# A change to a kernel

A Trainium2 kernel in Tile for eight cores. Each change is traced through the code before it is run; then its result is given, and at the end why.

## The inputs

From the reference program:

~~~python
kernel_name = 'mk_early_fusion_d1_tok_img768_r4_190a8d'
~~~

The reference program's inputs, by name, type and shape, before any split over the cores:

~~~text
x: bfloat16 [32, 3, 96, 96]
txt: bfloat16 [32, 128, 192]
L0_tok_W: bfloat16 [192, 768]
L0_tok_b: bfloat16 [192]
L0_tok_cls_tok: bfloat16 [1, 1, 192]
L0_tok_pos_emb: bfloat16 [1, 37, 192]
L0_attn_W_qkv: bfloat16 [192, 4608]
L0_attn_b_qkv: bfloat16 [4608]
L0_attn_W_proj: bfloat16 [1536, 192]
L0_attn_b_proj: bfloat16 [192]
L0_ffn_gate_w: bfloat16 [8, 192]
L0_ffn_w13: bfloat16 [8, 1024, 192]
L0_ffn_w2: bfloat16 [8, 192, 512]
L0_ffn_norm_w: bfloat16 [8, 192]
~~~

## The kernel

This version passes the check below.

~~~python
import contextlib
import ml_dtypes
import numpy as np
import concourse.bass as bass
import concourse.tile as tile
from concourse import mybir
F32 = mybir.dt.float32
F16 = mybir.dt.float16
BF16 = mybir.dt.bfloat16
AF = mybir.ActivationFunctionType
ALU = mybir.AluOpType
AX = mybir.AxisListType
PSUM = bass.MemoryType.PSUM
DRAM = bass.MemoryType.DRAM
D = 192
T = 165
NI = 37
NX = 128
CAP = 1650.0
ROWS = 8 * T
RSC = float(1.0 / np.sqrt(np.float32(192.0)))
HOLD = 4
def input_shard_spec():
    c8 = ("core_a", "core_b", "hbm")
    return {
        "x": (c8, None, None, None),
        "txt": (c8, None, None),
        "L0_ffn_w13": (c8, None, None),
        "L0_ffn_w2": (c8, None, None),
        "L0_ffn_norm_w": (c8, None),
    }
def kernel(tc, ins, outs):
    nc = tc.nc
    out = outs[0]
    groups = [list(range(8))]
    k = np.arange(128)[:, None]
    m = np.arange(128)[None, :]
    one = np.ones((128, 128))
    selm = np.zeros((128, 4 * NI))
    for c in range(4 * NI):
        selm[c % NI, c] = 1.0
        selm[NI if c % NI == 0 else NI + 1, c] = 1.0
    pmv = np.tile(np.concatenate([np.ones(8), np.zeros(8)])[None, :], (128, 1))
    cst_np = np.concatenate([k == m, k < m, one, (k < NI) * one, (k < 2 * NI) * one, (m >= NI) * one, (m >= 2 * NI) * one,
                             selm, pmv], axis=1).astype(np.float16)
    NCST = cst_np.shape[1]
    cst_d = nc.inline_tensor(cst_np, name="cst16")
    idb_d = nc.inline_tensor(np.eye(128).astype(ml_dtypes.bfloat16), name="cstid")
    with contextlib.ExitStack() as st:
        sm = st.enter_context(tc.tile_pool(name="small", bufs=4))
        cp = st.enter_context(tc.tile_pool(name="const", bufs=1))
        dr = st.enter_context(tc.tile_pool(name="dram", bufs=1, space=DRAM))
        pbig = st.enter_context(tc.tile_pool(name="pbig", bufs=3, space=PSUM))
        pe_ = st.enter_context(tc.tile_pool(name="pe", bufs=2, space=PSUM))
        stw = st.enter_context(contextlib.ExitStack())
        w1 = stw.enter_context(tc.tile_pool(name="work1", bufs=1))
        wk = stw.enter_context(tc.tile_pool(name="work", bufs=2))
        stp = stw.enter_context(contextlib.ExitStack())
        pro = stp.enter_context(tc.tile_pool(name="pro", bufs=1, side="right"))
        def big():
            return pbig.tile([128, 1024], F32, name="big")
        warm = cp.tile([128, 512], BF16, name="warm")
        nc.vector.memset(warm[:], 0.0)
        idb = cp.tile([128, 128], BF16, name="idb")
        nc.sync.dma_start(out=idb[:], in_=idb_d[:, :])
        xs = pro.tile([96, 12, 96], BF16, name="w13d")
        nc.scalar.dma_start(out=xs[:], in_=ins["x"].rearrange("b c y w -> y (b c) w"))
        tokw = pro.tile([128, 1536], BF16, name="w13s")[0:96, :].rearrange("p (i f) -> p i f", i=2)
        nc.sync.dma_start(out=tokw, in_=ins["L0_tok_W"].rearrange("(i e) f -> e i f", e=96))
        txt = pro.tile([NX, 4, D], BF16, name="txt")
        nc.scalar.dma_start(out=txt[:], in_=ins["txt"].rearrange("b t d -> t b d"))
        W = ins["L0_attn_W_qkv"]
        bq = ins["L0_attn_b_qkv"][:].unsqueeze(0)
        wA = [w1.tile([128, 1536], BF16, name=f"wA{c}") for c in range(3)]
        wB = [w1.tile([128, 1536], BF16, name=f"wB{c}") for c in range(3)]
        def wload(c):
            s_ = slice(c * 1536, (c + 1) * 1536)
            nc.sync.dma_start(out=wB[c][0:64, :], in_=W[128:192, s_])
            nc.sync.dma_start(out=wA[c][:], in_=W[0:128, s_])
            nc.gpsimd.dma_start(out=wB[c][127:128, :], in_=bq[:, s_])
        tab = pro.tile([NI + 2, D], BF16, name="tab")
        nc.sync.dma_start(out=tab[0:NI, :], in_=ins["L0_tok_pos_emb"][0])
        nc.scalar.dma_start(out=tab[NI:NI + 1, :], in_=ins["L0_tok_cls_tok"][0])
        nc.scalar.dma_start(out=tab[NI + 1:NI + 2, :], in_=ins["L0_tok_b"][:].unsqueeze(0))
        cst = cp.tile([128, NCST], F16, name="cst")
        nc.sync.dma_start(out=cst[:], in_=cst_d[:, :])
        wload(2)
        wload(0)
        wload(1)
        bproj = w1.tile([128, D], BF16, name="bproj")
        nc.sync.dma_start(out=bproj[:], in_=ins["L0_attn_b_proj"][:].unsqueeze(0).to_broadcast([128, D]))
        w2s = pro.tile([96, 2, 512], BF16, name="w2s")
        nc.sync.dma_start(out=w2s[:], in_=ins["L0_ffn_w2"][0].rearrange("(a p) h -> p a h", p=96))
        nwa = pro.tile([128, 2], BF16, name="nwa")
        nw = ins["L0_ffn_norm_w"][0].unsqueeze(1)
        nc.gpsimd.dma_start(out=nwa[:, 0:1], in_=nw[0:128, :])
        nc.gpsimd.dma_start(out=nwa[0:64, 1:2], in_=nw[128:192, :])
        nc.gpsimd.dma_start(out=nwa[64:128, 1:2], in_=nw[128:192, :])
        gate8 = pro.tile([8, D], BF16, name="gate8")
        nc.gpsimd.dma_start(out=gate8[:], in_=ins["L0_ffn_gate_w"][:, :])
        mhalf = cp.tile([128, 4], F32, name="mhalf")
        nc.vector.memset(mhalf[:], -0.5)
        ebase = cp.tile([128, 4], F32, name="ebase")
        nc.vector.memset(ebase[:], float(np.e))
        pT = w1.tile([96, 2368], BF16, name="pT")[0:48, :].rearrange("p (a b) -> p a b", a=16)
        nc.vector.memset(pT[:, :, 0:4 * NI:NI], 0.0)
        mv1 = cp.tile([128, 6, 2], F32, name="mv1")
        nc.vector.memset(mv1[:], 1.0)
        mv2 = cp.tile([128, 6, 2], F32, name="mv2")
        nc.vector.memset(mv2[:], 1.0)
        a16s = []
        for i in range(2):
            t_ = w1.tile([83, 4, 166], F16, name=f"a16_{i}")
            nc.vector.memset(t_[:, :, 165:166], 0.0)
            a16s.append(t_)
        zT = [cp.tile([128, 3, n_], F16, name=f"zT{n_}") for n_ in (512, 256)]
        nc.gpsimd.memset(zT[0][:, :, 495:512], 0.0)
        nc.gpsimd.memset(zT[1][:, :, 165:256], 0.0)
        idn = cst[:, 0:128]
        selb = pro.tile([NI + 2, 4 * NI], BF16, name="selb")
        nc.vector.tensor_copy(selb[:], cst[0:NI + 2, 896:896 + 4 * NI])
        def cm_(i, rows, cols):
            return cst[0:rows, i * 128:i * 128 + cols]
        ntok = [NX] * 4 + [3 * NI, NI]
        st.enter_context(tc.manual_schedule(engines={mybir.EngineType.PE, mybir.EngineType.Activation, mybir.EngineType.DVE}))
        wps = big()
        for _ in range(11):
            nc.tensor.matmul(wps[:, 0:512], warm[:, 0:128], warm[:], start=True, stop=True)
        tr = pro.tile([96, 2, 16, 3, 16], BF16, name="ew1")
        wt = w1.tile([96, 16, D], BF16, name="wp")[0:48]
        xr = pro.tile([96, 4, 6, 48], BF16, name="ew0")
        for b in range(4):
            nc.vector.tensor_copy(xr[:, b].rearrange("y g (c p) -> y g c p", c=3), xs[:, 3 * b:3 * b + 3, :].rearrange("y c (g p) -> y g c p", g=6))
        for i in range(2):
            nc.vector.tensor_copy(tr[:, i], tokw[:, i, :].rearrange("e (c py px) -> e py c px", c=3, py=16))
        def xflip(b, eng):
            pp = pe_.tile([48, 6, 96], BF16, name="pE")
            for gx in range(6):
                nc.tensor.transpose(pp[:, gx, :], xr[:, b, gx, :], idb[0:96, 0:96])
            o0 = b * NI + 1
            eng(pT[:, :, o0:o0 + 36].rearrange("p py (gy gx) -> p py gy gx", gx=6),
                pp[:].rearrange("p gx (gy py) -> p py gy gx", py=16))
        xflip(0, nc.scalar.copy)
        xflip(1, nc.vector.tensor_copy)
        xflip(2, nc.scalar.copy)
        for i in range(2):
            pp = pbig.tile([48, 16, 128], BF16, name="big")
            for py in range(16):
                nc.tensor.transpose(pp[:, py, 0:96], tr[:, i, py].rearrange("e c px -> e (c px)"), idb[0:96, 0:96])
            nc.vector.tensor_copy(wt[:, 0:8, i * 96:(i + 1) * 96], pp[:, 0:8, 0:96])
            nc.scalar.copy(wt[:, 8:16, i * 96:(i + 1) * 96], pp[:, 8:16, 0:96])
        hsrc = [txt[:, b, :] for b in range(4)] + [None, None]
        def tokens(i):
            nt = ntok[4 + i]
            c0 = 3 * NI * i
            po = big()
            for c in range(16):
                nc.tensor.matmul(po[0:nt, 0:D], pT[:, c, c0:c0 + nt], wt[:, c, :], start=(c == 0), stop=False)
            nc.tensor.matmul(po[0:nt, 0:D], selb[:, c0:c0 + nt], tab[:], start=False, stop=True)
            h_ = pro.tile([128, D], F32, name=f"himg{i}")
            nc.scalar.copy(h_[0:nt, :], po[0:nt, 0:D])
            hsrc[4 + i] = h_
        def stats(h, nt, mv):
            bs = sm.tile([128, 6], F32, name="bs")
            nc.vector.bn_stats(bs[0:nt, :], h[0:nt, :])
            nc.vector.bn_aggr(mv[0:nt, :], bs[0:nt, :])
        def rsq(dst, src):
            t_ = sm.tile([128, 4], F32, name="lnt")
            n_ = dst.shape[1]
            nc.gpsimd.tensor_scalar(t_[:, 0:n_], src, 1e-5, None, op0=ALU.add)
            nc.gpsimd.tensor_tensor(dst, t_[:, 0:n_], mhalf[:, 0:n_], op=ALU.pow)
        def hilo(v32, nt, hl):
            nc.scalar.activation(hl[0:nt, 0:192], v32[0:nt, :], AF.Identity)
            nc.vector.tensor_sub(hl[0:nt, 192:256], v32[0:nt, 128:192], hl[0:nt, 128:192])
            nc.vector.tensor_sub(hl[0:nt, 256:384], v32[0:nt, 0:128], hl[0:nt, 0:128])
        def transp(hl, nt):
            pp = pbig.tile([128, 3, 128], F16, name="big")
            for c in range(3):
                nc.tensor.transpose(pp[:, c, 0:nt], hl[0:nt, c * 128:(c + 1) * 128], cm_(0, nt, nt))
            return pp
        hnT = [w1.tile([128, 3, T], F16, name=f"hnT{b}") for b in range(4)]
        hnI = w1.tile([128, 2, 4 * NI], F16, name="hnI")
        hres = [None] * 6
        hls = {}
        def ln1a(i):
            nt = ntok[i]
            h = hsrc[i]
            hn = wk.tile([128, D], F32, name="hn")
            nc.vector.tensor_scalar(hn[0:nt, :], h[0:nt, :], mv1[0:nt, i, 0:1], rs1[i][0:nt, :], op0=ALU.subtract, op1=ALU.mult)
            hl = wk.tile([128, 384], F16, name="hl")
            hilo(hn, nt, hl)
            nc.vector.memset(hl[0:nt, 255:256], 1.0)
            hls[i] = hl
        def ln1b(i):
            nt = ntok[i]
            pp = transp(hls[i], nt)
            if i < 4:
                nc.scalar.copy(hnT[i][:, :, NI:T], pp[:, :, 0:nt])
            else:
                c0 = (i - 4) * 3 * NI
                nc.scalar.copy(hnI[:, :, c0:c0 + nt], pp[:, 0:2, 0:nt])
                for bl in range(nt // NI):
                    nc.vector.tensor_copy(hnT[(i - 4) * 3 + bl][:, :, 0:NI], pp[:, :, bl * NI:(bl + 1) * NI])
        def residual(i):
            nt = ntok[i]
            hr = cp.tile([128, D], F32, name=f"hres{i}")
            nc.gpsimd.tensor_tensor(hr[0:nt, :], hsrc[i][0:nt, :], bproj[0:nt, :], op=ALU.add)
            hres[i] = hr
        rs1t = cp.tile([128, 6], F32, name="rs1t")
        rs1 = [rs1t[:, i:i + 1] for i in range(6)]
        wp = w1.tile([96, 16, D], BF16, name="wp")
        nc.sync.dma_start(out=wp[:], in_=ins["L0_attn_W_proj"].rearrange("(a p) d -> p a d", p=96))
        w13s = pro.tile([128, 8, D], BF16, name="w13s")
        nc.sync.dma_start(out=w13s[:], in_=ins["L0_ffn_w13"][0].rearrange("(a p) d -> p a d", p=128))
        wpair = [None] * 2
        def dup(c):
            nc.vector.tensor_copy(wB[c][64:127, :], wB[c][0:63, :])
            if c < 2:
                wpair[c] = []
                for i, w_ in enumerate((wA[c], wB[c])):
                    t_ = w1.tile([128, 4, 2, 64], BF16, name=f"wbp{c}{i}")
                    nc.vector.tensor_copy(t_[:].rearrange("p s g d -> p g s d"),
                                          w_[:].rearrange("p (g s d) -> p g s d", g=2, s=4)[:, :, :, 128:192])
                    wpair[c].append(t_)
        vd = [dr.tile([T, 1536], F16, name=f"vd{b}") for b in range(4)]
        vsbs = {}
        def vproj(i, hfs=(0, 1)):
            nt = ntok[i]
            if hfs[0] == 0:
                vsbs[i] = w1.tile([128, 1536], F16, name="vsb")
            vsb = vsbs[i]
            for hf in hfs:
                pv = big()
                for c in range(2):
                    for kt in range(2):
                        lw = hnI[:, kt, (i - 4) * 3 * NI:(i - 4) * 3 * NI + nt] if i >= 4 else hnT[i][:, kt, NI:T]
                        c0 = (hf * 2 + c) * 384
                        nc.tensor.matmul(pv[0:nt, c * 512:c * 512 + 384], lw, (wA, wB)[kt][2][:, c0:c0 + 384], start=(kt == 0), stop=(kt == 1))
                eng = nc.scalar.copy if hf else nc.vector.tensor_copy
                eng(vsb[0:nt, hf * 768:(hf + 1) * 768].rearrange("p (a b) -> p a b", a=2),
                    pv[0:nt, :].rearrange("p (a b) -> p a b", a=2)[:, :, 0:384])
            if hfs[-1] == 0:
                return
            if i < 4:
                nc.sync.dma_start(out=vd[i][NI:T, :], in_=vsb[0:nt, :])
            else:
                for bl in range(nt // NI):
                    nc.sync.dma_start(out=vd[(i - 4) * 3 + bl][0:NI, :], in_=vsb[bl * NI:(bl + 1) * NI, :])
        vt = [None] * 4
        def vload(b):
            rows = vd[b][:].rearrange("t (s d) -> (t s) d", d=D).rearrange("(h r) d -> r h d", r=T)
            v0 = wk.tile([83, 8, D], F16, name="v0")
            v1 = wk.tile([82, 8, D], F16, name="v1")
            nc.sync.dma_start(out=v0[:], in_=rows[0:83])
            nc.sync.dma_start(out=v1[:], in_=rows[83:165])
            vt[b] = (v0, v1)
        def v4(ap, g):
            return ap.rearrange("p (t s) -> p t s", s=8)[:, :, g * 4:g * 4 + 4]
        def qkproj(b, res):
            rhs_h = [hnT[b][:, kt, :] for kt in range(3)]
            qa = [wk.tile([128, ROWS], F16, name=f"qa{i}") for i in range(2)]
            qb = wk.tile([128, ROWS], F16, name="qb")
            ka = [wk.tile([128, ROWS], F16, name=f"ka{i}") for i in range(2)]
            kb = wk.tile([128, ROWS], F16, name="kb")
            res.extend([(qa[0], ka[0]), (qa[0], ka[1]), (qa[1], ka[0]), (qb, kb)])
            pend = []
            def flush():
                for f_ in pend:
                    f_()
                pend.clear()
            def lo_op(out_, pin, hi_):
                pend.append(lambda: nc.vector.tensor_sub(out_, pin, hi_))
            def chunk_a(which, g):
                dst = (qa, ka)[which]
                wk3 = (wA[which], wB[which], wA[which])
                ps = big()
                p4 = ps[:].rearrange("p (s t) -> p s t", s=4)
                for s4 in range(4):
                    c0 = (g * 4 + s4) * D
                    for kt in range(3):
                        nc.tensor.matmul(p4[:, s4, 0:T], wk3[kt][:, c0:c0 + 128], rhs_h[kt], start=(kt == 0), stop=(kt == 2))
                pin = p4[:, :, 0:T].rearrange("p s t -> p t s")
                nc.scalar.activation(v4(dst[0][:], g), pin, AF.Identity)
                flush()
                lo_op(v4(dst[1][:], g), pin, v4(dst[0][:], g))
            def chunk_b(which):
                ps = big()
                p4 = ps[:].rearrange("p (s t) -> p s t", s=4)
                for s4 in range(4):
                    for kt in range(3):
                        lw = wpair[which][kt % 2][:, s4].rearrange("p g d -> p (g d)")
                        nc.tensor.matmul(p4[:, s4, 0:T], lw, rhs_h[kt], start=(kt == 0), stop=(kt == 2))
                hi = (qb, kb)[which]
                flush()
                for g in range(2):
                    pin = p4[g * 64:(g + 1) * 64, :, 0:T].rearrange("p s t -> p t s")
                    (nc.vector.tensor_copy if which and g else nc.scalar.copy)(v4(hi[0:64, :], g), pin)
                    if which == 0:
                        lo_op(v4(qb[64:128, :], g), pin, v4(hi[0:64, :], g))
                if which == 1:
                    nc.gpsimd.tensor_copy(kb[64:128, :], kb[0:64, :])
            chunk_b(1)
            yield
            chunk_a(1, 0)
            yield
            chunk_a(1, 1)
            yield
            chunk_b(0)
            yield
            chunk_a(0, 0)
            yield
            chunk_a(0, 1)
            yield
            flush()
        oT = [None] * 4
        oI = w1.tile([96, 2, 3, 8 * NI], F16, name="oI")
        last_exp = [None]
        class Unit:
            def __init__(self, b, hp, pairs):
                self.b, self.hp, self.pairs = b, hp, pairs
                self.a16 = a16s[hp % 2]
                self.nm = sm.tile([83, 4], F32, name="nm")
                self.ss = sm.tile([83, 4], F32, name="ss")
            def energy(self, ih):
                h = self.hp * 2 + ih
                nm, a16 = self.nm, self.a16
                pE = pe_.tile([83, 2, T], F32, name="pE")
                for j in range(2):
                    q0 = h * T + j * 82
                    for n_, (q_, k_) in enumerate(self.pairs):
                        nc.tensor.matmul(pE[:, j, :], q_[:, q0:q0 + 83], k_[:, h * T:(h + 1) * T], start=(n_ == 0), stop=(n_ == 3))
                nc.vector.tensor_reduce(nm[:, 2 * ih:2 * ih + 2], pE[:], axis=AX.X, op=ALU.max, negate=True)
                for j in range(2):
                    u = 2 * ih + j
                    nc.scalar.activation(a16[:, u, 0:T], pE[:, j, :], AF.Exp, bias=nm[:, u:u + 1], accum_out=self.ss[:, u:u + 1])
            def diag(self):
                rr = sm.tile([83, 4], F32, name="rr")
                nc.vector.reciprocal(rr[:], self.ss[:])
                self.dg = wk.tile([83, 4, 83], F16, name="dg")
                nc.vector.tensor_tensor(self.dg[:], cm_(0, 83, 83).unsqueeze(1).to_broadcast([83, 4, 83]), rr[:].unsqueeze(2).to_broadcast([83, 4, 83]), op=ALU.mult)
            def flip(self):
                pA = big()[0:83, :].rearrange("p (k c) -> p k c", k=2)
                for kt in range(2):
                    for u in range(4):
                        c0 = (u // 2) * T + (u % 2) * 82
                        nc.tensor.matmul(pA[:, kt, c0:c0 + 83], self.a16[:, u, kt * 83:kt * 83 + 83], self.dg[:, u, :], start=True, stop=True)
                self.at = wk.tile([83, 2, 2 * T], F16, name="at")
                nc.scalar.activation(self.at[:], pA[:, :, 0:2 * T], AF.Copy, scale=RSC)
            def av(self):
                b, hp = self.b, self.hp
                pO = big()[0:96, :].rearrange("p (k c) -> p k c", k=2)
                for dh in range(2):
                    for ih in range(2):
                        for kt in range(2):
                            kk = 83 - kt
                            nc.tensor.matmul(pO[:, dh, ih * T:(ih + 1) * T], vt[b][kt][:, hp * 2 + ih, dh * 96:(dh + 1) * 96],
                                             self.at[0:kk, kt, ih * T:(ih + 1) * T], start=(kt == 0), stop=(kt == 1))
                nc.vector.tensor_copy(oT[b][:, :, hp * 2 * T:(hp * 2 + 2) * T], pO[:, :, 0:2 * T])
                if hp == 0 and b < 3:
                    nc.gpsimd.tensor_copy(oI[:, :, b, :], oT[b][:, :, 0:8 * NI])
        slot = {0: 0, 1: 1, 2: 2, 4: 3, 3: 4, 5: 5}
        def proj(i):
            nt = ntok[i]
            pP = big()
            n_ = 0
            for s in range(8):
                for dh in range(2):
                    if i < 4:
                        lw = oT[i][:, dh].rearrange("p (t s) -> p t s", s=8)[:, NI:T, s]
                    elif i == 4:
                        lw = oI[:, dh].rearrange("p b (t s) -> p (b t) s", s=8)[:, :, s]
                    else:
                        lw = oT[3][:, dh].rearrange("p (t s) -> p t s", s=8)[:, 0:NI, s]
                    nc.tensor.matmul(pP[0:nt, 0:D], lw, wp[:, s * 2 + dh, :], start=(n_ == 0), stop=(n_ == 15))
                    n_ += 1
            nc.vector.tensor_add(hres[i][0:nt, :], pP[0:nt, 0:D], hres[i][0:nt, :])
            stats(hres[i], nt, mv2[:, slot[i], :])
        ealls = [cp.tile([128, 8, n_], F16, name=f"eall{n}") for n, n_ in enumerate((1024, 1024, 768))]
        gT = cp.tile([128, 2, 8], BF16, name="gT")
        def experts():
            nwf = pro.tile([128, 2], F32, name="nwf")
            nc.vector.tensor_copy(nwf[:], nwa[:])
            ews = [pro.tile([128, n_], F16, name=f"ew{n}") for n, n_ in enumerate((1024, 1024, 768))]
            for a in range(2):
                ppa = pbig.tile([128, 4, 128], BF16, name="big")
                for c in range(4):
                    nc.tensor.transpose(ppa[:, c, :], w13s[:, a * 4 + c, 0:128], idb[:])
                nc.scalar.activation(ews[0][:, a * 512:(a + 1) * 512], ppa[:].rearrange("p a b -> p (a b)"), AF.Copy, scale=nwf[:, 0:1])
                yield
            pw2 = pbig.tile([128, 4, D], BF16, name="big")
            for j in range(4):
                for a in range(2):
                    nc.tensor.transpose(pw2[:, j, a * 96:(a + 1) * 96], w2s[:, a, j * 128:(j + 1) * 128], idb[0:96, 0:96])
            nc.vector.tensor_copy(ews[2][:], pw2[:].rearrange("p a b -> p (a b)"))
            yield
            w13d = pro.tile([128, 8, 2, 64], BF16, name="w13d")
            for r in range(2):
                nc.gpsimd.tensor_copy(w13d[:, :, r, :], w13s[:, :, 128:192])
            for a in range(2):
                ppb = pbig.tile([128, 4, 128], BF16, name="big")
                for c in range(4):
                    nc.tensor.transpose(ppb[:, c, :], w13d[:, a * 4 + c, :, :].rearrange("p a b -> p (a b)"), idb[:])
                nc.scalar.activation(ews[1][:, a * 512:(a + 1) * 512], ppb[:].rearrange("p a b -> p (a b)"), AF.Copy, scale=nwf[:, 1:2])
                yield
            yield
            for n in (0, 2, 1):
                with tc.collective(replica_groups=groups, shared_outs=[ealls[n][:]], sems=1) as cc:
                    (rs_,) = cc.sems
                    cc.remote_dma_broadcast_einops(ealls[n][:], ews[n][:], remote_sem=rs_, repeat="R p f -> S p R f")
                    cc.wait_inc(rs_, 16, acquire=[ealls[n][:]])
            g8 = pro.tile([8, 2, 128], BF16, name="g8")
            nc.vector.tensor_copy(g8[:, 0, :], gate8[:, 0:128])
            nc.vector.tensor_copy(g8[:, 1, 0:64], gate8[:, 128:192])
            nc.vector.tensor_copy(g8[:, 1, 64:128], gate8[:, 128:192])
            pg = pbig.tile([128, 2, 8], BF16, name="big")
            for a in range(2):
                nc.tensor.transpose(pg[:, a, :], g8[:, a, :], idb[0:8, 0:8])
            nc.vector.tensor_copy(gT[:], pg[:])
        lsc = cp.tile([128, 6], F32, name="lsc")
        zhl = [None] * 6
        sel = cp.tile([128, 6, 8], F16, name="sel")
        wgt = cp.tile([128, 6, 8], F32, name="wgt")
        tiles_of = [(0, 1, 2, 4), (3, 5)]
        def gating(g):
            tl = tiles_of[g]
            n_ = len(tl)
            s0 = slot[tl[0]]
            sl = slice(s0, s0 + n_)
            var = mv2[:, sl, 1]
            rstd = sm.tile([128, 4], F32, name="rstd2")[:, 0:n_]
            q = sm.tile([128, 4, 4], F32, name="q4")
            q0, q1, q2, q3 = (q[:, c, 0:n_] for c in range(4))
            G = nc.gpsimd
            G.tensor_scalar(q3, var, 1e-5, None, op0=ALU.add)
            G.tensor_tensor(rstd, q3, mhalf[:, 0:n_], op=ALU.pow)
            G.tensor_tensor(q0, rstd, rstd, op=ALU.mult)
            G.tensor_tensor(q0, q0, var, op=ALU.mult)
            G.tensor_scalar(q1, q0, 4.0, 1e-6, op0=ALU.mult, op1=ALU.add)
            G.tensor_tensor(q2, q1, mhalf[:, 0:n_], op=ALU.pow)
            yield
            yield
            yield
            zsc = sm.tile([128, 4], F32, name="zsc")
            nc.vector.scalar_tensor_tensor(zsc[:, 0:n_], q2, 2.0, rstd, op0=ALU.mult, op1=ALU.mult)
            nc.vector.scalar_tensor_tensor(lsc[:, sl], q1, 0.5, q2, op0=ALU.mult, op1=ALU.mult)
            for a in range(n_):
                i = tl[a]
                nt = ntok[i]
                z = wk.tile([128, D], F32, name="hn")
                nc.vector.tensor_scalar(z[0:nt, :], hres[i][0:nt, :], mv2[0:nt, s0 + a, 0:1], zsc[0:nt, a:a + 1], op0=ALU.subtract, op1=ALU.mult)
                zhl[i] = cp.tile([128, 384], F16, name=f"zhl{i}")
                hilo(z, nt, zhl[i])
                if a % 2:
                    yield
            if g == 1:
                yield
            for a in range(n_):
                i = tl[a]
                nt = ntok[i]
                pp = transp(zhl[i], nt)
                nc.scalar.copy(zT[g][:, :, a * 128:a * 128 + nt], pp[:, :, 0:nt])
                if a % 2:
                    yield
            if g == 1:
                yield
            pl = big()
            for a in range(n_):
                for kt in range(3):
                    nc.tensor.matmul(pl[:, a * 8:a * 8 + 8], zT[g][:, kt, a * 128:(a + 1) * 128], gT[:, kt % 2, :], start=(kt == 0), stop=(kt == 2))
            yield
            def bc(ap):
                return ap.to_broadcast([128, n_, 8])
            lg = sm.tile([128, 4, 8], F32, name="lg")[:, 0:n_, :]
            nc.vector.tensor_tensor(lg, pl[:, 0:8 * n_].rearrange("p (a e) -> p a e", e=8), bc(lsc[:, sl].unsqueeze(2)), op=ALU.mult)
            m8 = sm.tile([128, 4, 8], F32, name="m8")
            for a in range(n_):
                nc.vector.max(m8[:, a, :], lg[:, a, :])
            nc.vector.tensor_tensor(sel[:, sl, :], lg, bc(m8[:, 0:n_, 1:2]), op=ALU.is_ge)
            dd = sm.tile([128, 4], F32, name="dd")[:, 0:n_]
            nc.vector.tensor_tensor(dd, m8[:, 0:n_, 1], m8[:, 0:n_, 0], op=ALU.subtract)
            ex = sm.tile([128, 4], F32, name="ex")[:, 0:n_]
            if g == 0:
                nc.scalar.activation(ex, dd, AF.Exp)
                last_exp[0] = nc.cur_bb.bb.instructions[-1]
            else:
                nc.gpsimd.tensor_tensor(ex, ebase[:, 0:n_], dd, op=ALU.pow)
            yield
            if g == 1:
                yield
                counts()
                yield
                positions()
                yield
            is1 = sm.tile([128, 4, 8], F32, name="is1")[:, 0:n_, :]
            nc.vector.tensor_tensor(is1, lg, bc(m8[:, 0:n_, 0:1]), op=ALU.is_ge)
            w1_ = sm.tile([128, 4], F32, name="w1")[:, 0:n_]
            w2_ = sm.tile([128, 4], F32, name="w2")[:, 0:n_]
            nc.vector.tensor_scalar(w1_, ex, 1.0, None, op0=ALU.add)
            nc.vector.reciprocal(w1_, w1_)
            nc.vector.tensor_tensor(w2_, w1_, ex, op=ALU.mult)
            nc.vector.tensor_tensor(w1_, w1_, w2_, op=ALU.subtract)
            nc.vector.tensor_tensor(is1, is1, bc(w1_.unsqueeze(2)), op=ALU.mult)
            wg = wgt[:, sl, :]
            nc.vector.tensor_tensor(wg, sel[:, sl, :], bc(w2_.unsqueeze(2)), op=ALU.mult)
            nc.vector.tensor_tensor(wg, wg, is1, op=ALU.add)
            yield
        order = [0, 1, 2, 4, 3, 5]
        cnt = cp.tile([128, 8], F32, name="cnt")
        call = cp.tile([128, 8, 8], F32, name="call")
        posl = cp.tile([128, 6, 8], F32, name="posl")
        msk = cp.tile([128, 8], F32, name="msk")
        cw = cp.tile([128, 6, 8], F32, name="cw")
        pid = nc.vector.partition_id()
        nc.vector.tensor_copy(msk[:], cst[:, bass.ds(NCST - 8 - pid, 8)])
        def counts():
            pc = big()
            for n_, i in enumerate(order):
                nc.tensor.matmul(pc[:, 0:8], cm_(2, ntok[i], 128), sel[0:ntok[i], slot[i], :], start=(n_ == 0), stop=(n_ == 5))
            nc.vector.tensor_copy(cnt[:], pc[:, 0:8])
            with tc.collective(replica_groups=groups, shared_outs=[call[:]], sems=1) as cc:
                (rs_,) = cc.sems
                cc.remote_dma_broadcast_einops(call[:], cnt[:], remote_sem=rs_, repeat="R p f -> S p R f")
                cc.wait_inc(rs_, 16, acquire=[call[:]])
        def positions():
            pl_ = big()
            for i in order:
                if i < 3:
                    terms = [(2, b2) for b2 in range(i)] + [(1, i), ((3, 4, 2)[i], 4)]
                elif i == 4:
                    terms = [(5, 0), (6, 1), (1, 4)]
                elif i == 3:
                    terms = [(2, 0), (2, 1), (2, 2), (2, 4), (2, 5), (1, 3)]
                else:
                    terms = [(2, 0), (2, 1), (2, 2), (2, 4), (1, 5)]
                sl = slot[i] * 8
                for n_, (ci, src) in enumerate(terms):
                    kk = ntok[src]
                    nc.tensor.matmul(pl_[:, sl:sl + 8], cm_(ci, kk, 128), sel[0:kk, slot[src], :], start=(n_ == 0), stop=(n_ == len(terms) - 1))
            nc.vector.tensor_copy(posl[:], pl_[:, 0:48].rearrange("p (a e) -> p a e", e=8))
        def combine_weights():
            cmk = cp.tile([128, 8, 8], F32, name="cmk")
            nc.vector.tensor_mul(cmk[:], call[:], msk[:].unsqueeze(2).to_broadcast([128, 8, 8]))
            off = cp.tile([128, 8], F32, name="off")
            nc.vector.tensor_reduce(off[:], cmk[:].rearrange("p r e -> p e r"), axis=AX.X, op=ALU.add)
            nc.vector.tensor_tensor(posl[:], posl[:], off[:].unsqueeze(1).to_broadcast([128, 6, 8]), op=ALU.add)
            nc.vector.scalar_tensor_tensor(cw[:], posl[:], CAP, wgt[:], op0=ALU.is_lt, op1=ALU.mult)
            sx = cp.tile([128, 6], F32, name="sx")
            nc.vector.tensor_reduce(sx[:], cw[:], axis=AX.X, op=ALU.add)
            nc.vector.tensor_tensor(sx[:], sx[:], lsc[:], op=ALU.mult)
            for i in order:
                nt = ntok[i]
                nc.vector.scalar_tensor_tensor(hres[i][0:nt, :], zhl[i][0:nt, 0:192], sx[0:nt, slot[i]:slot[i] + 1], hres[i][0:nt, :], op0=ALU.mult, op1=ALU.add)
        def step(*gens):
            for g_ in gens:
                next(g_, None)
        dup(2)
        stats(hsrc[0], 128, mv1[:, 0, :])
        rsq(rs1t[:, 0:1], mv1[:, 0:1, 1])
        for i in range(1, 4):
            stats(hsrc[i], 128, mv1[:, i, :])
        rsq(rs1t[:, 1:4], mv1[:, 1:4, 1])
        ln1a(0)
        tokens(0)
        stats(hsrc[4], ntok[4], mv1[:, 4, :])
        rsq(rs1t[:, 4:5], mv1[:, 4:5, 1])
        ln1b(0)
        vproj(0)
        dup(0)
        ln1a(4)
        dup(1)
        ln1b(4)
        allpairs = [[], [], [], []]
        for _ in qkproj(0, allpairs[0]):
            pass
        ln1a(1)
        vproj(4)
        vload(0)
        ln1b(1)
        xflip(3, nc.scalar.copy)
        ex_ = experts()
        gate0 = gating(0)
        gate1 = gating(1)
        prev = None
        for b in range(4):
            oT[b] = wk.tile([96, 2, ROWS], F16, name="oT")
            nq = qkproj(b + 1, allpairs[b + 1]) if b < 3 else None
            for hp in range(4):
                un = Unit(b, hp, allpairs[b])
                un.energy(0)
                if b < 3:
                    if hp == 0:
                        vproj(b + 1, (0,))
                    else:
                        step(nq)
                if prev is not None:
                    prev.flip()
                if b == 3:
                    step(gate0) if hp else None
                un.energy(1)
                if b < 3:
                    if hp == 0:
                        residual(b)
                        vproj(b + 1, (1,))
                        vload(b + 1) if b < 2 else None
                    else:
                        step(nq)
                elif hp:
                    step(gate0)
                un.diag()
                if prev is not None:
                    prev.av()
                if b == 3:
                    if hp == 0:
                        residual(4)
                        residual(3)
                        residual(5)
                        proj(2)
                        proj(4)
                    step(gate0)
                elif hp == 1 and b > 0:
                    proj(b - 1)
                if b == 0:
                    if hp == 1:
                        tokens(1)
                    elif hp == 2:
                        stats(hsrc[5], NI, mv1[:, 5, :])
                        rsq(rs1t[:, 5:6], mv1[:, 5:6, 1])
                        ln1a(2)
                    elif hp == 3:
                        ln1b(2)
                if b == 1:
                    if hp == 2:
                        ln1a(3)
                        ln1a(5)
                    elif hp == 3:
                        ln1b(3)
                        ln1b(5)
                if (b == 0 and hp > 0) or b == 1:
                    step(ex_)
                if b == 2 and hp == 1:
                    vproj(5)
                    vload(3)
                prev = un
            if nq is not None:
                for _ in nq:
                    pass
        step(ex_)
        stp.close()
        fp = st.enter_context(tc.tile_pool(name="ffn", bufs=2, side="right", reuse_waits="tile"))
        f1 = st.enter_context(tc.tile_pool(name="ffn1", bufs=1, side="right", reuse_waits="tile"))
        ov = out.rearrange("(r b) t d -> b t r d", b=4)
        mines = []
        held_ops = []
        def accumulate(g, e, a0, src):
            tl = tiles_of[g]
            for a in (a0, a0 + 1):
                i = tl[a]
                nt = ntok[i]
                dst = hres[i][0:nt, :] if e < 7 else mines[g][0:nt, a, :]
                nc.vector.scalar_tensor_tensor(dst, src[0:nt, a - a0, :], cw[0:nt, slot[i], e:e + 1], hres[i][0:nt, :], op0=ALU.mult, op1=ALU.add)
        def gu_step(g, e, j, act):
            N = (495, 165)[g]
            ps = big()
            for gu in range(2):
                for kt in range(2):
                    c0 = gu * 512 + j * 128
                    nc.tensor.matmul(ps[:, gu * 512:gu * 512 + N], ealls[kt][:, e, c0:c0 + 128], zT[g][:, kt, 0:N], start=(kt == 0), stop=(kt == 1))
            sg = fp.tile([128, N], F16, name="sg")
            nc.scalar.activation(sg[:], ps[:, 0:N], AF.Silu)
            nc.vector.tensor_mul(act[:, j, :], sg[:], ps[:, 512:512 + N])
        def down(g, e, act):
            tl = tiles_of[g]
            nl = len(tl)
            for a0 in range(0, nl, 2):
                pm_ = pe_.tile([128, 2, D], F32, name="pE")
                for a in (a0, a0 + 1):
                    nt = ntok[tl[a]]
                    for j in range(4):
                        nc.tensor.matmul(pm_[0:nt, a - a0, :], act[:, j, a * 128:a * 128 + nt], ealls[2][:, e, j * D:(j + 1) * D], start=(j == 0), stop=(j == 3))
                if g == 0 and e < HOLD:
                    m16 = f1.tile([128, 2, D], F16, name=f"m16_{e}_{a0}")
                    if a0 + 2 == nl:
                        nt = ntok[tl[a0 + 1]]
                        nc.scalar.copy(m16[:, 0, :], pm_[:, 0, :])
                        nc.scalar.copy(m16[0:nt, 1, :], pm_[0:nt, 1, :])
                    else:
                        nc.scalar.copy(m16[:], pm_[:])
                    held_ops.append((g, e, a0, m16))
                else:
                    accumulate(g, e, a0, pm_)
        every = [None, None]
        def gather(g):
            nl = len(tiles_of[g])
            with tc.collective(replica_groups=groups, shared_outs=[every[g][:]], sems=1) as cc:
                (rs_,) = cc.sems
                cc.remote_dma_broadcast_einops(every[g][:].rearrange("p r a d -> p r (a d)"), mines[g][:].rearrange("p a d -> p (a d)"), remote_sem=rs_, repeat="R p f -> S p R f")
                cc.wait_inc(rs_, 16, acquire=[every[g][:]])
            for bl in range(nl - 1):
                b = 3 * g + bl
                nc.sync.dma_start(out=ov[b, NI:T], in_=every[g][:, :, bl, :])
                nc.sync.dma_start(out=ov[b, 0:NI], in_=every[g][bl * NI:(bl + 1) * NI, :, nl - 1, :])
        def ffn():
            last = None
            for g in range(2):
                for e in range(8):
                    act = fp.tile([128, 4, (495, 165)[g]], F16, name="act")
                    for j in range(4):
                        gu_step(g, e, j, act)
                        if j == 1 and last is not None:
                            down(*last)
                            if last[:2] == (0, 7):
                                gather(0)
                        if g == 0 and e == HOLD and j == 0:
                            combine_weights()
                        if g == 0 and e > HOLD and held_ops:
                            accumulate(*held_ops.pop(0))
                        yield
                    last = (g, e, act)
            down(*last)
            gather(1)
        while True:
            try:
                next(gate0)
            except StopIteration:
                break
        prev.flip()
        ffn_ = ffn()
        step(ffn_, ffn_)
        prev.av()
        step(ffn_)
        proj(5)
        proj(3)
        step(ffn_, gate1)
        for n_ in range(12):
            step(ffn_, gate1)
        for _ in gate1:
            pass
        stw.close()
        f2 = st.enter_context(tc.tile_pool(name="ffn2", bufs=1))
        for g2 in range(2):
            nl2 = len(tiles_of[g2])
            mines.append(f2.tile([128, nl2, D], BF16, name=f"mine{g2}"))
            nc.gpsimd.memset(mines[g2][:, nl2 - 1, :], 0.0)
            every[g2] = f2.tile([128, 8, nl2, D], BF16, name=f"every{g2}")
        for _ in ffn_:
            pass
~~~

## The check

Each version is built for the chip and then run in the instruction-level simulator with its race detector on. The run must end, and the outputs must be finite and agree with the reference within bounds. A version can fail by a data race, a semaphore race, a deadlock, NaN or inf, wrong values, a read of memory that it has not written, or a refusal by the build. The simulator fills memory that was never written with NaN and refuses most reads of bytes that still belong to an earlier tile. Tile gives a tile its slot at its first write; tiles of one tag take their slots in the order in which the code first writes them, while other ready work may be reordered; a deadlock over slots is found when the kernel is built. The race detector takes semaphore waits and drains, with what follows from them, as order. Queue order serves between TensorE's matmuls and transposes, except in the row-tile case below; on another engine it does not order a compute instruction's write after an earlier compute instruction's read, whatever the distance. It also counts as data races, when nothing orders them, two engines on one PSUM bank and 32-partition quadrant, reads included; two matmuls from different row tiles of one tiling mode into one bank and quadrant; and two Pool instructions in which different Q7 cores both read or both write the same 16 partitions, the cores being counted from each operand's start partition. A wait on an engine's compute instruction covers its earlier compute instructions. Most reads of SBUF or PSUM bytes last written under another tensor's name are refused, padding included.

## Change 1, to the kernel above

~~~diff
--- before.py
+++ after.py
@@ -85,8 +85,8 @@
         cst = cp.tile([128, NCST], F16, name="cst")
         nc.sync.dma_start(out=cst[:], in_=cst_d[:, :])
         wload(2)
+        wload(1)
         wload(0)
-        wload(1)
         bproj = w1.tile([128, D], BF16, name="bproj")
         nc.sync.dma_start(out=bproj[:], in_=ins["L0_attn_b_proj"][:].unsqueeze(0).to_broadcast([128, D]))
         w2s = pro.tile([96, 2, 512], BF16, name="w2s")
@@ -118,14 +118,15 @@
         nc.gpsimd.memset(zT[1][:, :, 165:256], 0.0)
         idn = cst[:, 0:128]
         selb = pro.tile([NI + 2, 4 * NI], BF16, name="selb")
-        nc.vector.tensor_copy(selb[:], cst[0:NI + 2, 896:896 + 4 * NI])
         def cm_(i, rows, cols):
             return cst[0:rows, i * 128:i * 128 + cols]
         ntok = [NX] * 4 + [3 * NI, NI]
-        st.enter_context(tc.manual_schedule(engines={mybir.EngineType.PE, mybir.EngineType.Activation, mybir.EngineType.DVE}))
-        wps = big()
-        for _ in range(11):
-            nc.tensor.matmul(wps[:, 0:512], warm[:, 0:128], warm[:], start=True, stop=True)
+        st.enter_context(tc.manual_schedule(engines={mybir.EngineType.PE, mybir.EngineType.Activation, mybir.EngineType.DVE, mybir.EngineType.Pool}))
+        def keep_warm(n):
+            wps = big()
+            for _ in range(n):
+                nc.tensor.matmul(wps[:, 0:512], warm[:, 0:128], warm[:], start=True, stop=True)
+        keep_warm(12)
         tr = pro.tile([96, 2, 16, 3, 16], BF16, name="ew1")
         wt = w1.tile([96, 16, D], BF16, name="wp")[0:48]
         xr = pro.tile([96, 4, 6, 48], BF16, name="ew0")
@@ -143,12 +144,13 @@
         xflip(0, nc.scalar.copy)
         xflip(1, nc.vector.tensor_copy)
         xflip(2, nc.scalar.copy)
-        for i in range(2):
-            pp = pbig.tile([48, 16, 128], BF16, name="big")
-            for py in range(16):
-                nc.tensor.transpose(pp[:, py, 0:96], tr[:, i, py].rearrange("e c px -> e (c px)"), idb[0:96, 0:96])
-            nc.vector.tensor_copy(wt[:, 0:8, i * 96:(i + 1) * 96], pp[:, 0:8, 0:96])
-            nc.scalar.copy(wt[:, 8:16, i * 96:(i + 1) * 96], pp[:, 8:16, 0:96])
+        def wflip():
+            for i in range(2):
+                pp = pbig.tile([48, 16, 128], BF16, name="big")
+                for py in range(16):
+                    nc.tensor.transpose(pp[:, py, 0:96], tr[:, i, py].rearrange("e c px -> e (c px)"), idb[0:96, 0:96])
+                nc.vector.tensor_copy(wt[:, 0:8, i * 96:(i + 1) * 96], pp[:, 0:8, 0:96])
+                nc.scalar.copy(wt[:, 8:16, i * 96:(i + 1) * 96], pp[:, 8:16, 0:96])
         hsrc = [txt[:, b, :] for b in range(4)] + [None, None]
         def tokens(i):
             nt = ntok[4 + i]
@@ -164,13 +166,13 @@
             bs = sm.tile([128, 6], F32, name="bs")
             nc.vector.bn_stats(bs[0:nt, :], h[0:nt, :])
             nc.vector.bn_aggr(mv[0:nt, :], bs[0:nt, :])
-        def rsq(dst, src):
+        def rsq(dst, src, mu=None, nb=None):
             t_ = sm.tile([128, 4], F32, name="lnt")
             n_ = dst.shape[1]
             nc.gpsimd.tensor_scalar(t_[:, 0:n_], src, 1e-5, None, op0=ALU.add)
             nc.gpsimd.tensor_tensor(dst, t_[:, 0:n_], mhalf[:, 0:n_], op=ALU.pow)
+            nc.vector.scalar_tensor_tensor(nb, mu, -1.0, dst, op0=ALU.mult, op1=ALU.mult)
         def hilo(v32, nt, hl):
-            nc.scalar.activation(hl[0:nt, 0:192], v32[0:nt, :], AF.Identity)
             nc.vector.tensor_sub(hl[0:nt, 192:256], v32[0:nt, 128:192], hl[0:nt, 128:192])
             nc.vector.tensor_sub(hl[0:nt, 256:384], v32[0:nt, 0:128], hl[0:nt, 0:128])
         def transp(hl, nt):
@@ -186,8 +188,9 @@
             nt = ntok[i]
             h = hsrc[i]
             hn = wk.tile([128, D], F32, name="hn")
+            hl = wk.tile([128, 384], F16, name="hl")
+            nc.scalar.activation(hl[0:nt, 0:192], h[0:nt, :], AF.Identity, bias=nb1t[0:nt, i:i + 1], scale=rs1[i][0:nt, :])
             nc.vector.tensor_scalar(hn[0:nt, :], h[0:nt, :], mv1[0:nt, i, 0:1], rs1[i][0:nt, :], op0=ALU.subtract, op1=ALU.mult)
-            hl = wk.tile([128, 384], F16, name="hl")
             hilo(hn, nt, hl)
             nc.vector.memset(hl[0:nt, 255:256], 1.0)
             hls[i] = hl
@@ -198,20 +201,19 @@
                 nc.scalar.copy(hnT[i][:, :, NI:T], pp[:, :, 0:nt])
             else:
                 c0 = (i - 4) * 3 * NI
-                nc.scalar.copy(hnI[:, :, c0:c0 + nt], pp[:, 0:2, 0:nt])
                 for bl in range(nt // NI):
                     nc.vector.tensor_copy(hnT[(i - 4) * 3 + bl][:, :, 0:NI], pp[:, :, bl * NI:(bl + 1) * NI])
+                nc.scalar.copy(hnI[:, :, c0:c0 + nt], pp[:, 0:2, 0:nt])
         def residual(i):
             nt = ntok[i]
             hr = cp.tile([128, D], F32, name=f"hres{i}")
             nc.gpsimd.tensor_tensor(hr[0:nt, :], hsrc[i][0:nt, :], bproj[0:nt, :], op=ALU.add)
             hres[i] = hr
         rs1t = cp.tile([128, 6], F32, name="rs1t")
+        nb1t = cp.tile([128, 6], F32, name="nb1t")
         rs1 = [rs1t[:, i:i + 1] for i in range(6)]
-        wp = w1.tile([96, 16, D], BF16, name="wp")
-        nc.sync.dma_start(out=wp[:], in_=ins["L0_attn_W_proj"].rearrange("(a p) d -> p a d", p=96))
-        w13s = pro.tile([128, 8, D], BF16, name="w13s")
-        nc.sync.dma_start(out=w13s[:], in_=ins["L0_ffn_w13"][0].rearrange("(a p) d -> p a d", p=128))
+        def rsq1(i0, i1):
+            rsq(rs1t[:, i0:i1], mv1[:, i0:i1, 1], mv1[:, i0:i1, 0], nb1t[:, i0:i1])
         wpair = [None] * 2
         def dup(c):
             nc.vector.tensor_copy(wB[c][64:127, :], wB[c][0:63, :])
@@ -428,6 +430,7 @@
             sl = slice(s0, s0 + n_)
             var = mv2[:, sl, 1]
             rstd = sm.tile([128, 4], F32, name="rstd2")[:, 0:n_]
+            nb = sm.tile([128, 4], F32, name="nb2")
             q = sm.tile([128, 4, 4], F32, name="q4")
             q0, q1, q2, q3 = (q[:, c, 0:n_] for c in range(4))
             G = nc.gpsimd
@@ -443,15 +446,21 @@
             zsc = sm.tile([128, 4], F32, name="zsc")
             nc.vector.scalar_tensor_tensor(zsc[:, 0:n_], q2, 2.0, rstd, op0=ALU.mult, op1=ALU.mult)
             nc.vector.scalar_tensor_tensor(lsc[:, sl], q1, 0.5, q2, op0=ALU.mult, op1=ALU.mult)
-            for a in range(n_):
-                i = tl[a]
-                nt = ntok[i]
-                z = wk.tile([128, D], F32, name="hn")
-                nc.vector.tensor_scalar(z[0:nt, :], hres[i][0:nt, :], mv2[0:nt, s0 + a, 0:1], zsc[0:nt, a:a + 1], op0=ALU.subtract, op1=ALU.mult)
-                zhl[i] = cp.tile([128, 384], F16, name=f"zhl{i}")
-                hilo(z, nt, zhl[i])
-                if a % 2:
-                    yield
+            nc.vector.scalar_tensor_tensor(nb[:, 0:n_], mv2[:, sl, 0], -1.0, zsc[:, 0:n_], op0=ALU.mult, op1=ALU.mult)
+            for a0 in range(0, n_, 2):
+                zz = []
+                for a in (a0, a0 + 1):
+                    i = tl[a]
+                    nt = ntok[i]
+                    z = wk.tile([128, D], F32, name="hn")
+                    zhl[i] = cp.tile([128, 384], F16, name=f"zhl{i}")
+                    nc.scalar.activation(zhl[i][0:nt, 0:192], hres[i][0:nt, :], AF.Identity, bias=nb[0:nt, a:a + 1], scale=zsc[0:nt, a:a + 1])
+                    nc.vector.tensor_scalar(z[0:nt, :], hres[i][0:nt, :], mv2[0:nt, s0 + a, 0:1], zsc[0:nt, a:a + 1], op0=ALU.subtract, op1=ALU.mult)
+                    zz.append((z, nt, zhl[i]))
+                for a_ in zz:
+                    hilo(*a_)
+                yield
+            yield
             if g == 1:
                 yield
             for a in range(n_):
@@ -553,22 +562,30 @@
         def step(*gens):
             for g_ in gens:
                 next(g_, None)
+        stats(hsrc[0], 128, mv1[:, 0, :])
+        wflip()
+        rsq1(0, 1)
+        nc.vector.tensor_copy(selb[:], cst[0:NI + 2, 896:896 + 4 * NI])
+        ln1a(0)
+        ln1b(0)
+        tokens(0)
+        wp = w1.tile([96, 16, D], BF16, name="wp")
+        nc.sync.dma_start(out=wp[:], in_=ins["L0_attn_W_proj"].rearrange("(a p) d -> p a d", p=96))
+        w13s = pro.tile([128, 8, D], BF16, name="w13s")
+        nc.sync.dma_start(out=w13s[:], in_=ins["L0_ffn_w13"][0].rearrange("(a p) d -> p a d", p=128))
         dup(2)
-        stats(hsrc[0], 128, mv1[:, 0, :])
-        rsq(rs1t[:, 0:1], mv1[:, 0:1, 1])
         for i in range(1, 4):
             stats(hsrc[i], 128, mv1[:, i, :])
-        rsq(rs1t[:, 1:4], mv1[:, 1:4, 1])
-        ln1a(0)
-        tokens(0)
+        vproj(0, (0,))
         stats(hsrc[4], ntok[4], mv1[:, 4, :])
-        rsq(rs1t[:, 4:5], mv1[:, 4:5, 1])
-        ln1b(0)
-        vproj(0)
-        dup(0)
+        rsq1(4, 5)
         ln1a(4)
+        vproj(0, (1,))
+        keep_warm(4)
         dup(1)
         ln1b(4)
+        dup(0)
+        rsq1(1, 4)
         allpairs = [[], [], [], []]
         for _ in qkproj(0, allpairs[0]):
             pass
@@ -594,8 +611,6 @@
                         step(nq)
                 if prev is not None:
                     prev.flip()
-                if b == 3:
-                    step(gate0) if hp else None
                 un.energy(1)
                 if b < 3:
                     if hp == 0:
@@ -604,7 +619,7 @@
                         vload(b + 1) if b < 2 else None
                     else:
                         step(nq)
-                elif hp:
+                elif hp >= 2:
                     step(gate0)
                 un.diag()
                 if prev is not None:
@@ -624,7 +639,7 @@
                         tokens(1)
                     elif hp == 2:
                         stats(hsrc[5], NI, mv1[:, 5, :])
-                        rsq(rs1t[:, 5:6], mv1[:, 5:6, 1])
+                        rsq1(5, 6)
                         ln1a(2)
                     elif hp == 3:
                         ln1b(2)
@@ -658,6 +673,20 @@
                 nt = ntok[i]
                 dst = hres[i][0:nt, :] if e < 7 else mines[g][0:nt, a, :]
                 nc.vector.scalar_tensor_tensor(dst, src[0:nt, a - a0, :], cw[0:nt, slot[i], e:e + 1], hres[i][0:nt, :], op0=ALU.mult, op1=ALU.add)
+        acc2 = {}
+        def held_add(g, e, a0, src):
+            tl = tiles_of[g]
+            for a in (a0, a0 + 1):
+                i = tl[a]
+                nt = ntok[i]
+                sc = cw[0:nt, slot[i], e:e + 1]
+                if e == 0:
+                    acc2[i] = f1.tile([128, D], F32, name=f"acc{i}")
+                    nc.scalar.activation(acc2[i][0:nt, :], src[0:nt, a - a0, :], AF.Copy, scale=sc)
+                else:
+                    tm = fp.tile([128, D], F32, name="tm")
+                    nc.scalar.activation(tm[0:nt, :], src[0:nt, a - a0, :], AF.Copy, scale=sc)
+                    nc.gpsimd.tensor_tensor(acc2[i][0:nt, :], acc2[i][0:nt, :], tm[0:nt, :], op=ALU.add)
         def gu_step(g, e, j, act):
             N = (495, 165)[g]
             ps = big()
@@ -712,8 +741,12 @@
                                 gather(0)
                         if g == 0 and e == HOLD and j == 0:
                             combine_weights()
-                        if g == 0 and e > HOLD and held_ops:
-                            accumulate(*held_ops.pop(0))
+                        if g == 0 and e >= HOLD and held_ops and (e, j) > (HOLD, 0):
+                            held_add(*held_ops.pop(0))
+                        if g == 0 and e == 7 and j == 2:
+                            for i in tiles_of[0]:
+                                nt = ntok[i]
+                                nc.vector.tensor_add(hres[i][0:nt, :], hres[i][0:nt, :], acc2[i][0:nt, :])
                         yield
                     last = (g, e, act)
             down(*last)
~~~

### Trace

1. Hunks in order.
   - The DMA loads of `wA`/`wB` go 2, 1, 0.
   - The `selb` copy moves. Pool joins `manual_schedule`. The warm-up becomes `keep_warm(n)`.
   - The flips into `wt` become `wflip()`.
   - `rsq` gains a DVE `scalar_tensor_tensor` writing `nb`. `hilo` loses its ACT cast.
   - `ln1a` makes the hi part on ACT with `bias=nb1t`, `scale=rs1`. In `ln1b` the `hnI` copy goes last.
   - `nb1t` and `rsq1` are new. The `wp` and `w13s` loads move down.
   - `gating` gets `nb2`, works in pairs and gains a yield.
   - The prologue is reordered, `vproj(0)` is split, and `keep_warm(4)` is added.
   - The b == 3 steps of `gate0` drop from 10 at most to fewer.
   - `held_add` with `acc{i}` and `tm` replaces `accumulate` for held tiles, and a merge comes at e 7, j 2.

2. Does the moved `wp` break the "wp" tag (`w1`, one slot)? `wt` is first written inside `wflip()`, now called late. `wp = w1.tile(...)` and its DMA come after `wflip()` and `tokens(0)`, so the first writes stay in the order `wt`, `wp`. `tokens(1)` at b 0, hp 1 still reads `wt`, so the `wp` DMA needs that release. The DMA is on SP, which is not in the manual set, so other ready loads can go ahead. The first reader of `wp` is `proj(0)` at b 1, hp 1, after `tokens(1)`. No engine in fixed order needs `wp` earlier, so no cycle exists.

3. Other shared tags in `pro`: `w13s` follows `tokw`, whose readers are the `tr` copies, traced long before. `tr` ("ew1") is read by `wflip`, and `ews[1]` is written in `experts` from b 1, hp 0 on. `xr` ("ew0") is last read by `xflip(3)`, before the loop. Names `wp` and `w13s` are used only inside functions called after their assignment.

4. The prologue by hand: `stats(0)`, `wflip`, `rsq1(0,1)`, `selb`, `ln1a(0)`, `ln1b(0)`, `tokens(0)`, `dup(2)`, `stats(1..3)`, `vproj(0,(0,))`. `vproj(0)` reads `hnT[0][:, kt, NI:T]` from `ln1b(0)` and `wB[2][64:127]` from `dup(2)`; both are earlier. With hfs (0,) it returns before the DMA; (1,) fetches `vsbs[0]`, fills columns 768–1535 and stores. `vproj(4)` takes the single `vsb` slot only afterwards. `dup(1)` and `dup(0)` both precede `qkproj(0)`. `selb` is written before `tokens(0)` reads it.

5. Is every `nb1t` column written before use? Column 0 comes from `rsq1(0,1)`, column 4 from `rsq1(4,5)` before `ln1a(4)`, columns 1–3 from `rsq1(1,4)` before `ln1a(1)`, and column 5 at b 0, hp 2, before `ln1a(5)` at b 1. `stats(1..3)` precede `rsq1(1,4)`. Rows above nt come from `mv1`, set to 1.0. No `rsq` call keeps the old two-argument form.

6. The value of hi: ACT computes `x*rs + (-mu*rs)`, DVE `(x-mu)*rs`. `hilo` then takes lo = v32 − hi with the hi actually stored, so a rounding difference lands in lo. The memset of column 255 still follows `hilo`. The Trainium skill on ScalarE allows scale and bias as per-partition pointers; both are fp32 [nt, 1] here.

7. Gating pairs: two `z` tiles ("hn", two slots) are alive until both `hilo` calls, so two slots suffice; the next pair waits on DVE work already traced. `nb[:, 0:n_]` is written from `mv2` and `zsc` before the ACT reads. For `gate0` the steps at b 3 are 1, 1, 2, 2, then the `while` loop drains it. Its first step follows `proj(2)` and `proj(4)`, so all four of its `mv2` slots are ready. `gate1` gets 13 steps and is then drained before `stw.close()`, which matters since it uses `wk`.

8. Pool in code order: can one Pool instruction wait on something later in the code? Tiles first written by Pool are `lnt`, `q4`, `rstd2`, `hres`, `w13d` and `mines`. `w13d` waits for `xs`, read only by the early `xr` copies. The `mines` memset follows `stw.close()`, after `prev.av()`, `proj(5)`, `proj(3)` and the end of `gate1`. The broadcasts come in the same order on all eight cores, and their inputs are traced before them. No backward edge appears.

9. The held path. `down(0..3)` run at e 1..4, j 1, and append 8 entries. `combine_weights` runs at (4,0), step 17 of `ffn`; 16 steps were taken before `gate1` ended, so `posl` and `call` exist. Pops: (4,1), (4,2), (4,3), then four at e 5, the eighth at (6,0). `down(3)` runs before the pop at (4,1), so the queue is complete. Entries for e 0 come first, creating `acc2` for all of 0, 1, 2, 4 before any add reads it.

10. The merge at (7,2) follows `down(6)` at (7,1) and precedes `down(7)`, which reads `hres` into `mines`. Every expert counts once. Rows stay within nt, 111 for tile 4, and `m16` has those rows. In `held_add` Pool reads and writes SBUF at partition 0 only, each core on its own partitions. `tm` has two slots; the third ACT write waits for the Pool add of the first, already issued.

11. PSUM: `keep_warm(4)` takes one `pbig` slot, with only TensorE as writer. In `ln1b(4)`, DVE and ACT read one `pp`; the pairing existed, and the serialising of a bank between two engines applies in either order. `wflip` splits `pp` at 2 KiB, one bank per reader.

12. Space: new are four `acc` of 768 B, `tm` 2 × 768 B, and small tiles. The right side becomes about 20.6 KB against about 19 KB for `pro`; the left pools sum to roughly 176 KB. The total near 197 KB is under the roughly 208 KiB the Trainium skill gives for SBUF on trn2, by about 15 KiB.

13. The riskiest new access is the `acc2` accumulation, split between ACT and Pool and read by DVE; the pop count ending at (6,0) and the tracked dependencies close it. The next risk is Pool's fixed order, where step 8 finds no cycle. No fault is found, so a pass is forecast.

Verdict before the run: it passes the check (chance of passing: 84 in 100).

### Result

The version passed the check.

## Why change 1 passed

A near version deadlocked:

~~~text
concourse.bass_interp.DeadlockException: Deadlock detected!
Tile wp_193 (needed by I-276, InstTensorCopy from kernel.py::152) is waiting for a slot of tag 'wp' (without tag= or offset=, a tile's tag is its name) of pool 'work1' (bufs=1); all of that tag's slots are held by wp_232.
If the tiles on a line above must be live at the same time, raise bufs= for their tag or give some of them another tag.
Core 0, ins I-277, InstTensorCopy from kernel.py::153 deadlocked waiting for instruction I-276, InstTensorCopy from kernel.py::152 to complete in instruction I-277
[cut]
~~~

From that version to this one:

~~~diff
--- before.py
+++ after.py
@@ -215,8 +215,4 @@
         def rsq1(i0, i1):
             rsq(rs1t[:, i0:i1], mv1[:, i0:i1, 1], mv1[:, i0:i1, 0], nb1t[:, i0:i1])
-        wp = w1.tile([96, 16, D], BF16, name="wp")
-        nc.sync.dma_start(out=wp[:], in_=ins["L0_attn_W_proj"].rearrange("(a p) d -> p a d", p=96))
-        w13s = pro.tile([128, 8, D], BF16, name="w13s")
-        nc.sync.dma_start(out=w13s[:], in_=ins["L0_ffn_w13"][0].rearrange("(a p) d -> p a d", p=128))
         wpair = [None] * 2
         def dup(c):
@@ -574,4 +570,8 @@
         ln1b(0)
         tokens(0)
+        wp = w1.tile([96, 16, D], BF16, name="wp")
+        nc.sync.dma_start(out=wp[:], in_=ins["L0_attn_W_proj"].rearrange("(a p) d -> p a d", p=96))
+        w13s = pro.tile([128, 8, D], BF16, name="w13s")
+        nc.sync.dma_start(out=w13s[:], in_=ins["L0_ffn_w13"][0].rearrange("(a p) d -> p a d", p=128))
         dup(2)
         for i in range(1, 4):
@@ -765,5 +765,5 @@
         proj(3)
         step(ffn_, gate1)
-        for n_ in range(14):
+        for n_ in range(12):
             step(ffn_, gate1)
         for _ in gate1:
~~~

The place that could most easily have broken is the tag "wp" of pool `work1`, which has one slot and two tiles: `wt = w1.tile([96, 16, D], BF16, name="wp")[0:48]` and the projection weights `wp`. Tiles of one tag get the slot in the order in which the code first writes them. Change 1 wraps the writes of `wt` in `wflip()`, so they are now written where `wflip()` is called, among the prologue calls after `def step`. The passing version loads `wp` only after `wflip()` and `tokens(0)`, so `wt` is still first, and the `wp` DMA waits until `tokens(1)` has read `wt`; `proj` needs `wp` only later.

In the near version the `wp` load stood before `wpair = [None] * 2`, ahead of the `wflip()` call. The message says what followed: `wp_193`, needed by an `InstTensorCopy`, waits for the slot of tag 'wp' held by `wp_232`. Line 152 is the DVE copy into `wt` inside `wflip()`, and line 153, that of I-277, is the ACT copy after it. `wp_232` cannot be released before the `proj` calls, which in the fixed engine orders come behind the waiting copy. In the kernel before the change the flips were written inline above the load, which kept the order right. The rule comes from the stated slot order, and the message confirms it.

On a chip. No chip run of this version is shown, and a pass in the simulator leaves that open.

The trace in hindsight. Step 2 decided it: it asks about the "wp" tag, finds `wt` first written in `wflip()` before the moved load, and that is the order the near version reversed. Step 11 holds: "`wflip` splits `pp` at 2 KiB, one bank per reader" is right (8 × 128 × 2 B = 2048 B), and so is "with only TensorE as writer". Step 9, "The held path. `down(0..3)` run at e 1..4, j 1", recounts right: 2 entries each, 8 pops ending at (6,0). False: step 8, "Tiles first written by Pool are `lnt`, `q4`, `rstd2`, `hres`, `w13d` and `mines`" is incomplete. Pool also writes first to, among others, `zT` (by `memset`), `rs1t` (in `rsq`), `oI` (in `av`) and, in `gate1`, `ex`. The omission of these does no harm: `rs1t`, `oI` and the two `zT` tiles are each the only tile of their tag, and `ex` has two tiles for four slots. Step 12 rests on a rough total, "roughly 176 KB"; the pass settles that doubt, as it does the Pool order of step 8. Step 9's count of 16 `ffn` steps before `gate1` ends is right: 2 + 1 + 1 + 12. The drop from 14 to 12 was not run by itself.

To carry over. When a change moves first writes into a function called later, recheck for every single-slot tag that the earlier tile's first write still precedes the later tile's, its load included, at the call sites.
